# A change to a kernel

A Trainium2 kernel in raw Bass. Each change is traced through the code before it is run; then its result is given, and at the end why.

## The inputs

From the reference program:

~~~python
kernel_name = 'mk_gps_d1_gnn_r8_9b73bc'
~~~

The reference program's inputs, by name, type and shape:

~~~text
x: float32 [1250, 512]
src: int32 [21250]
dst: int32 [21250]
L0_gnn_gate_W: float32 [512, 4]
L0_gnn_gate_b: float32 [4]
L0_gnn_Wl: float32 [4, 2, 512, 512]
L0_gnn_bl: float32 [4, 2, 512]
L0_gnn_Wr: float32 [4, 2, 512, 512]
L0_mix_w_qkv: float32 [512, 1536]
L0_mix_w_out: float32 [512, 512]
L0_mix_b_out: float32 [512]
L0_ffn_gate_w: float32 [16, 512]
L0_ffn_expert_bias: float32 [16]
L0_ffn_shared_gate_up: float32 [1024, 512]
L0_ffn_shared_down: float32 [512, 512]
L0_ffn_expert_gate_up: float32 [16, 1024, 512]
L0_ffn_expert_down: float32 [16, 512, 512]
~~~

## The kernel

This version passes the check below. Parts that the changes do not touch are left out, as marked.

~~~python
import math
from contextlib import ExitStack
import concourse.bass as bass
from concourse import mybir
from concourse.alu_op_type import AluOpType as ALU
F32, F32R, BF16 = mybir.dt.float32, mybir.dt.float32r, mybir.dt.bfloat16
I16, I32, U32 = mybir.dt.int16, mybir.dt.int32, mybir.dt.uint32
ACT = mybir.ActivationFunctionType
AX = mybir.AxisListType
P = 128
N, D, E = 1250, 512, 21250
NT = math.ceil(N / P)
NP = NT * P
LAST = N - (NT - 1) * P
KD = D // P
CHUNKS = [(0, 428), (428, 426), (854, 426)]
EPS = 1e-5
ET = math.ceil(E / P)
EFULL = E // P
ETAIL = E - EFULL * P
WIN = 32
NW = NP // WIN
VISITS = 6
LONG = 3 * NW
ETP = ET + VISITS
KEY = 1312
WC = NT * WIN
PAIR_AFTER_Q = {2 * p + 1: p for p in range(6)}
PAIR_AFTER_KV = {i: 6 + i for i in range(NT)}
PAIR_AFTER_O = {2 * q + 1: 16 + q for q in range(4)}
GE = 4
HP = 4
VW = 130
NE, TOPK, FF = 16, 3, 512
GU = 2 * FF
ROUTED = (TOPK * N + NE * P) // P
TILES = NT + ROUTED
ROW = 528
GCOL, SCOL, TCOL = D, D + 4, D + 8
WB = GU // P + D // P
RB = 4
PREP_BANKS = (4, 6, 7)
DUMP = N
def program(nc, x, src, dst, gate_w, gate_b, wl, bl, wr, w_qkv, w_out, b_out, ffn_gate, ffn_bias,
            sh_gu, sh_dn, ex_gu, ex_dn, out):
    ctx = ExitStack()
    base = (nc.sbuf_base + 63) // 64 * 64
    def at(name, shape, dtype, offset):
        return nc.alloc_sbuf_tensor_at(name, shape, dtype, offset=base + offset)
    size = {F32: 4, F32R: 4, BF16: 2, I16: 2, I32: 4, U32: 4}
    place = [0]
    def here(name, shape, dtype):
        n = size[dtype]
        for s in shape[1:]:
            n *= s
        t = at(name, shape, dtype, place[0])
        place[0] += (n + 31) // 32 * 32
        assert base + place[0] <= nc.sbuf_usable_end, (name, place[0])
        return t
    ident = here("ident", [P, P], F32)
    ones_row = here("ones_row", [1, P], F32)
# ... lines 62 to 67 left out
    b1 = here("b1", [P, GE * KD], F32)
    bounds_i = here("bounds_i", [1, 3 * NW + 1], I32)
    ones_r = here("ones_r", [P, 2], F32R)
    fill = here("fill", [P, ROW], F32)
    place[0] = X0 = (place[0] + 255) // 256 * 256
    X = here("X", [P, NT, D], F32)
    XN = here("XN", [P, NT, D], F32)
    XT = here("XT", [P, KD, NP], F32)
    AT = here("AT", [P, NT, NP], I16)
    R0 = place[0]
    XN_L = at("XN_L", [P, NT, D], F32R, X0 + NT * D * 4)
    K = here("K", [P, NT, D], F32)
    V = here("V", [P, NT, HP, VW], F32)
    QT = here("QT", [P, KD, NP], F32)
    W0 = place[0]
    WQKV = here("WQKV", [P, KD, 3 * D], F32)
    WO = at("WO", [P, KD, D], F32, W0)
    expo = [here(f"expo{i}", [P, 512], F32) for i in range(2)]
    KVB = here("KVB", [P, HP, P], F32)
    KSB = here("KSB", [P, HP, P], F32)
# ... lines 88 to 105 left out
    place[0] = R0
# ... lines 107 to 114 left out
    row_f = here("row_f", [1, 3 * NW], F32)
    row_d = here("row_d", [1, NW], F32)
    place[0] = R0
    GT = here("GT", [P, KD, NP], F32)
    XN_H = at("XN_H", [P, NT, D], F32R, place[0])
    HT = here("HT", [P, KD, NP], F32)
    place[0] += 512
    W4 = [here(f"W{n}", [P, KD, D], F32) for n in ("l1", "r1", "l2", "r2")]
    b2 = here("b2", [1, D], F32)
    t1 = [here(f"t1_{i}", [P, D], F32) for i in range(2)]
    GH = here("GH", [P, NT, D], F32R)
    GL = at("GL", [P, NT, D], F32R, X0 + NT * D * 4)
    conv = [here(f"conv{i}", [P, NT, P], F32R) for i in range(2)]
    conv_low = here("conv_low", [P, NT, P], F32R)
    place[0] = X0 + NT * D * 4
    GUW = [here(f"GUW{s}", [P, 2, KD, GU], F32R) for s in "HL"]
    DNW = [here(f"DNW{s}", [P, 2, KD, D], F32R) for s in "HL"]
    raw = here("raw", [P, WB, D], F32)
# ... lines 133 to 146 left out
    XR = here("XR", [P, NT, ROW], F32)
# ... lines 148 to 158 left out
    M = here("M", [P, NT + 1, NE], F32)
# ... lines 160 to 167 left out
    upper = here("upper", [P, P], F32)
    ones2 = here("ones2", [P, P], F32)
    B = [ctx.enter_context(nc.psum_tensor(f"B{i}", [P, 512], F32)) for i in range(8)]
    slots = nc.dram_tensor("slots", [(TILES + 1) * P, ROW], F32, kind="Internal").ap()
    def sem(name):
        return ctx.enter_context(nc.semaphore(name))
    ready = {n: sem(n) for n in (
# ... lines 175 to 178 left out
        "at_pe", "den_done", "at_done", "o_pe", "o_done", "mix_setup",
        "hot_ready", "lhot_ready", "long_pe", "long_done", "at_ready", "win_pe", "win_done",
        "xn_h", "xn_l", "conv_done", "conv_l", "ag_low_pe", "ag_pe", "ag_inv", "ag_scaled", "ag_tpe", "ag_done",
        "h_pe", "h_done", "g_pe", "g_h", "g_done", "e_pe", "e_scaled", "e_gated", "e_done", "e_chain",
        "f_var", "f_std", "f_xn", "f_tpe", "f_tdone", "f_lg", "f_aff", "f_sel", "f_rank", "f_slots",
        "fill_made", "f_consts", "f_filled", "f_small", "f_placed", "f_shared", "f_base", "fgt_pe", "fgt_done",
        "prep_pe", "prep_h", "prep_l", "xg_in", "xt_tpe", "xt_h", "xt_l", "gate_pe", "up_pe",
        "sig_done", "hid_done", "h_tpe", "ht_h", "ht_l", "dn_pe", "y_done", "y_added", "y_free", "meta_done",
        "t_chain", "xg_read", "f_nt", "waited",
    )}
    w_in = [sem(f"w_in{i}") for i in range(4)]
    raw_in = [sem(f"raw_in{i}") for i in range(WB // RB)]
    S = ready
    block = ctx.enter_context(nc.Block())
    def cols(n):
        return slice(n * P, (n + 1) * P)
    def wait_first(eng, name, value):
        eng.wait_ge(S[name], value)
        eng.sem_inc(S["waited"], 1)
    def bank4(b):
        return B[b][:, :].rearrange("p (k n) -> p k n", k=KD)
    def experts(eng, tile):
        eng.wait_ge(S["f_nt"], 1)
        with eng.Fori(0, NE) as e:
            n = eng.value_load(nt_i[0:1, bass.ds(e, 1)], min_val=1, max_val=NT)
            tile(e, True)
            with eng.If(n > 1):
                with eng.Fori(1, n):
                    tile(e, False)
        n = eng.value_load(nt_i[0:1, NE:NE + 1], min_val=1, max_val=NT)
        with eng.Fori(0, n):
            tile(None, False)
    @block.sync
    def _(sp):
# ... lines 213 to 225 left out
        per = 8
# ... lines 227 to 230 left out
        sp.wait_ge(S["k_pe"], NT)
        sp.wait_ge(S["v_pe"], NT)
        sp.dma_start(WO[:, :, :], w_out.rearrange("(k p) n -> p k n", p=P)).then_inc(S["wqkv_in"], 16)
        mats = [wl[:, 0], wr[:, 0], wl[:, 1], wr[:, 1]]
        sp.wait_ge(S["o_pe"], NT)
        with sp.Fori(0, GE) as e:
            for m, (freed, per) in enumerate((("h_pe", 12), ("h_pe", 12), ("g_pe", NT), ("e_pe", NT))):
                sp.wait_ge(S[freed], e * per + 1)
                sp.dma_start(W4[m][:, :, :], mats[m][bass.ds(e, 1)].rearrange("o (k p) n -> p (o k) n", p=P)).then_inc(w_in[m], 16)
            sp.dma_start(b2[:, :], bl[bass.ds(e, 1), 1, :]).then_inc(w_in[3], 16)
        sp.wait_ge(S["e_done"], GE * NT + 2)
        sp.wait_ge(S["conv_done"], (GE + 1) * NT + 2)
        for r in range(WB // RB):
            w = sh_gu[r * RB * P:(r + 1) * RB * P, :] if r < 2 else sh_dn
            sp.dma_start(raw[:, r * RB:(r + 1) * RB, :], w.rearrange("(q p) d -> p q d", p=P)).then_inc(raw_in[r], 16)
# ... lines 246 to 250 left out
        sp.wait_ge(S["f_consts"], 1)
        sp.dma_start(slots[0:NP, :].rearrange("(t p) c -> p t c", p=P), XR[:, :, :]).then_inc(S["f_shared"], 16)
        def raw_blocks(e, r):
            w = ex_gu[bass.ds(e, 1), r * RB * P:(r + 1) * RB * P, :] if r < 2 else ex_dn[bass.ds(e, 1)]
            sp.dma_start(raw[:, r * RB:(r + 1) * RB, :], w.rearrange("o (q p) d -> p (o q) d", p=P)).then_inc(raw_in[r], 16)
# ... lines 256 to 262 left out
        def next_rows():
            g = sp.snap(tile_no, min_val=0, max_val=TILES - 1)
            sp.wait_ge(S["xt_tpe"], g + 1)
            sp.wait_ge(S["xg_read"], g + 1)
            sp.dma_start(xg[:, :], slots[bass.ds(g * P + P, P), :]).then_inc(S["xg_in"], 16)
            sp.reg_add(tile_no, tile_no, 1)
        sp.wait_ge(S["f_nt"], 1)
# ... lines 270 to 291 left out
    def _(pool):
        done = [0]
        def link(ins):
            done[0] += 1
            ins.then_inc(S["pool_chain"], 1)
            pool.wait_ge(S["pool_chain"], done[0])
# ... lines 298 to 301 left out
        link(pool.memset(e_raw[:, :, 1, :], 8191))
        pool.sem_inc(S["edge_fill"], 1)
        link(pool.memset(ones_r[:, :].bitcast(F32), 1.0))
        link(pool.memset(ident[:, :], 0.0))
        link(pool.affine_select(out=ident[:, :], in_=ident[:, :], compare_op=ALU.not_equal, fill=1.0,
                                base=0, pattern=[[-1, P]], channel_multiplier=1))
        link(pool.memset(valid[:, :], 1.0))
        link(pool.affine_select(out=valid[:, :], in_=valid[:, :], compare_op=ALU.is_ge, fill=0.0,
                                base=N - 1, pattern=[[-P, NT]], channel_multiplier=-1))
# ... lines 311 to 323 left out
        for e in range(GE):
            pool.dma_start(b1_rows[e * KD:(e + 1) * KD, :],
                           bl[e, 0].rearrange("(k p) -> k p", p=P)).then_inc(S["small_in"], 16)
        pool.dma_start(gw[:, :, :], gate_w.rearrange("(k p) n -> p k n", p=P)).then_inc(S["small_in"], 16)
        pool.dma_start(gb[:, :], gate_b.partition_broadcast(P)).then_inc(S["small_in"], 16)
# ... lines 329 to 340 left out
        for i in range(NT):
            pool.wait_ge(S["xn_h"], i + 1)
            pool.tensor_tensor(XN_L[:, i, :], XN[:, i, :], XN_H[:, i, :].bitcast(F32), ALU.subtract).then_inc(S["xn_l"], 1)
        pool.sem_inc(S["e_done"], 2)
        with pool.Fori(0, GE) as e:
            for i in range(NT):
                pool.wait_ge(S["e_gated"], e * NT + i + 3)
                pool.tensor_tensor(X[:, i, :], X[:, i, :], t1[i % 2][:, :], ALU.add).then_inc(S["e_done"], 1)
        pool.wait_ge(S["e_done"], GE * NT + 2)
        pool.wait_ge(S["conv_done"], (GE + 1) * NT + 2)
        link(pool.memset(XR[:, :, D:ROW], 0.0))
        pool.memset(XR[:, :, GCOL + TOPK:GCOL + TOPK + 1], 1.0)
        pool.iota(XR[:, :, SCOL + TOPK], pattern=[[P, NT]], base=0, channel_multiplier=1, **imprecise)
# ... lines 354 to 359 left out
        link(pool.affine_select(out=upper[:, :], in_=upper[:, :], compare_op=ALU.is_gt, fill=0.0,
                                base=0, pattern=[[1, P]], channel_multiplier=-1))
# ... lines 362 to 371 left out
        pool.reg_mov(tile_no, 0)
        def tile(scatter=None):
            g = pool.snap(tile_no, min_val=0, max_val=TILES - 1)
            if scatter is not None:
                r = P if scatter < NT - 1 else LAST
                for k in range(TOPK):
                    pool.indirect_dma_start(
                        out=slots, out_offset=bass.IndirectOffsetOnAxis(ap=sl_u[0:r, k, scatter:scatter + 1], axis=0),
                        in_=XR[0:r, scatter, :], in_offset=None).then_inc(S["f_placed"], 16)
            add_rows(g)
            pool.reg_add(tile_no, tile_no, 1)
        def add_rows(g):
            wait_first(pool, "y_done", g + 2)
            pool.indirect_dma_start(
                out=out, out_offset=bass.IndirectOffsetOnAxis(ap=y_tok[:, 0:1], axis=0),
                in_=y[:, :], in_offset=None, compute_op=ALU.add).then_inc(S["y_added"], 16)
            pool.wait_ge(S["y_added"], g * 16 + 16)
            pool.sem_inc(S["y_free"], 1)
# ... lines 390 to 397 left out
        add_rows(pool.snap(tile_no, min_val=NT + NE, max_val=TILES))
    @block.scalar
    def _(act):
# ... lines 401 to 409 left out
        def window_pair(p):
            for w in (2 * p, 2 * p + 1):
                act.wait_ge(S["win_pe"], w + 1)
                act.activation(AT[:, :, w * WIN:(w + 1) * WIN],
                               B[6 + w % 2][:, 0:WC].rearrange("p (a w) -> p a w", a=NT), ACT.Copy).then_inc(S["win_done"], 1)
# ... lines 415 to 422 left out
        for i in range(NT):
# ... lines 424 to 430 left out
            act.activation(V[:, i, :, 0:P], B[4 + i % 2][:, :].rearrange("p (h m) -> p h m", h=HP),
                           ACT.Copy).then_inc(S["v_done"], 1)
            window_pair(PAIR_AFTER_KV[i])
        act.wait_ge(S["kv_pe"], HP)
        for n in range(12):
# ... lines 436 to 439 left out
            else:
                act.wait_ge(S["at_done"], n - 1)
            act.activation(expo[n % 2][:, 0:w], B[2 + n % 2][:, 0:w], ACT.Copy, bias=1e-6).then_inc(S["den_done"], 1)
            if n < NT:
                act.activation(XN_H[:, n, :], XN[:, n, :], ACT.Copy).then_inc(S["xn_h"], 1)
        for i in sorted(PAIR_AFTER_O):
            window_pair(PAIR_AFTER_O[i])
        act.wait_ge(S["at_ready"], 1)
        for i in range(2):
            act.activation(conv[i][:, :, :], AT[:, :, cols(i)], ACT.Copy).then_inc(S["conv_done"], 1)
        for i in range(NT):
            act.wait_ge(S["ag_inv"], i + 1)
            if i >= 2:
                act.wait_ge(S["ag_tpe"], i - 1)
            act.activation(t1[i % 2][:, :], B[4 + i % 2][:, :], ACT.Copy, scale=inv_nat[:, i:i + 1]).then_inc(S["ag_scaled"], 1)
            act.activation(conv[i % 2][:, :, :], AT[:, :, cols((i + 2) % NT)], ACT.Copy).then_inc(S["conv_done"], 1)
        act.wait_ge(S["ag_tpe"], NT)
        act.sem_inc(S["h_done"], 2)
        act.wait_ge(S["small_in"], 16 * (GE + 3))
        with act.Fori(0, GE) as e:
            for n in range(12):
                (c, w), j = CHUNKS[n // KD], n % KD
                wait_first(act, "h_pe", e * 12 + n + 2)
                act.activation(HT[:, j, c:c + w], B[n % 2][:, 0:w], ACT.Relu,
                               bias=b1[:, bass.ds(e * KD + j, 1)]).then_inc(S["h_done"], 1)
            for i in range(NT):
                act.wait_ge(S["g_pe"], e * NT + i + 2)
                act.activation(GH[:, i, :], B[2 + i % 2][:, :], ACT.Copy).then_inc(S["g_h"], 1)
            for i in range(NT):
                act.wait_ge(S["e_pe"], e * NT + i + 2)
                act.wait_ge(S["e_done"], e * NT + i + 1)
                act.activation(t1[i % 2][:, :], B[4 + i % 2][:, :], ACT.Copy,
                               scale=inv_nat[:, i:i + 1]).then_inc(S["e_scaled"], 1)
                act.activation(conv[i % 2][:, :, :], AT[:, :, cols((i + 2) % NT)], ACT.Copy).then_inc(S["conv_done"], 1)
        act.wait_ge(S["f_var"], 1)
        act.activation(rstd[:, 1, :], rstd[:, 0, :], ACT.Sqrt).then_inc(S["f_std"], 1)
        act.preload_act_table(ACT.Sigmoid)
        for q in range(WB):
            act.wait_ge(S["prep_pe"], q + 1)
            dest = GUW[0][:, 0, :, cols(q)] if q < GU // P else DNW[0][:, 0, :, cols(q - GU // P)]
            act.activation(dest, bank4(PREP_BANKS[q % 3]), ACT.Copy).then_inc(S["prep_h"], 1)
            if 1 <= q <= NT:
                act.wait_ge(S["f_tpe"], q)
                act.activation(xft[(q - 1) % 2][:, :, :], bank4((q - 1) % 2), ACT.Copy).then_inc(S["f_tdone"], 1)
        act.wait_ge(S["xt_tpe"], 1)
        act.activation(xt[0][:, :, :], bank4(2), ACT.Copy).then_inc(S["xt_h"], 1)
        act.wait_ge(S["f_lg"], NT)
        act.activation(aff[:, :, :], B[3][:, 0:NT * NE].rearrange("p (t e) -> p t e", e=NE),
                       ACT.Sigmoid).then_inc(S["f_aff"], 1)
        def xt_high(n):
            act.wait_ge(S["xt_tpe"], n)
            act.activation(xt[0][:, :, :], bank4(2), ACT.Copy).then_inc(S["xt_h"], 1)
        act.sem_inc(S["y_done"], 1)
        tile_no = act.alloc_register("act_tile")
        act.reg_mov(tile_no, 0)
        def rows(g):
            act.wait_ge(S["dn_pe"], g + 1)
            act.wait_ge(S["meta_done"], g + 2)
            act.wait_ge(S["y_free"], g + 1)
            act.activation(y[:, :], B[5][:, :], ACT.Copy, scale=y_gate[:, 0:1]).then_inc(S["y_done"], 1)
        def tile(e, first):
            g = act.snap(tile_no, min_val=0, max_val=TILES - 1)
            par = None if e is None else (e + 1) & 1
            def blocks(*qs):
                for q in qs if first else ():
                    wait_first(act, "prep_pe", e * WB + (WB + q + 1))
                    if q < GU // P:
                        dest = GUW[0][:, bass.ds(par, 1), :, cols(q)]
                    else:
                        dest = DNW[0][:, bass.ds(par, 1), :, cols(q - GU // P)]
                    act.activation(dest.rearrange("p o k n -> p (o k) n"), bank4(PREP_BANKS[q % 3]),
                                   ACT.Copy).then_inc(S["prep_h"], 1)
# ... lines 512 to 523 left out
        rows(act.snap(tile_no, min_val=NT + NE, max_val=TILES))
    @block.vector
    def _(dve):
        done = [0]
        def link(ins):
            done[0] += 1
            ins.then_inc(S["chain"], 1)
            dve.wait_ge(S["chain"], done[0])
# ... lines 532 to 564 left out
        T = B[2][:, :].rearrange("p (g k t) -> p g k t", g=2, k=2)
# ... lines 566 to 612 left out
        def feature(n, dest, e_tile, bank, exp_sem, done_sem):
            dve.wait_ge(S[exp_sem], n + 1)
            link(dve.tensor_scalar(e_tile, e_tile, 1.0, None, ALU.min))
            dve.scalar_tensor_tensor(dest, bank, 0.0, e_tile, op0=ALU.max, op1=ALU.add).then_inc(S[done_sem], 1)
        def one_hots(slot, v, tile_col, window):
            dve.tensor_scalar(low1[:, slot, v, :], iota_low[:, :], lowT[:, tile_col], None, ALU.is_equal)
            return dve.tensor_scalar(key1[:, slot, v, :], iota_key[:, :], keyT[:, tile_col],
                                     neg_win[:, window], ALU.subtract, ALU.is_equal)
        def hot_pair(p):
            for w in (2 * p, 2 * p + 1):
                lo = dve.value_load(bounds_i[0:1, w:w + 1], min_val=0, max_val=ET - 1)
                if w >= 2:
                    dve.wait_ge(S["win_pe"], w - 1)
                for v in range(VISITS):
                    one_hots(w % 2, v, bass.ds(lo + v, 1), slice(w, w + 1)).then_inc(S["hot_ready"], 1)
# ... lines 628 to 656 left out
        with dve.If(long > 0):
            more = dve.alloc_register("dve_more")
            dve.reg_mov(more, 1)
            with dve.Fori(0, NW) as w:
                at = dve.value_load(bounds_i[0:1, bass.ds(w + NW, 1)], min_val=VISITS, max_val=ETP - 1)
                end = dve.value_load(bounds_i[0:1, bass.ds(w + 2 * NW, 1)], min_val=VISITS, max_val=ETP - 1)
                with dve.If(end > at):
                    with dve.Fori(at, end) as t:
                        m = dve.snap(more, min_val=1, max_val=NW * ET)
                        one_hots(0, 0, bass.ds(t, 1), bass.ds(w, 1)).then_inc(S["lhot_ready"], 1)
                        dve.wait_ge(S["long_pe"], m)
                        part = AT[:, :, bass.ds(w * WIN, WIN)]
# ... lines 669 to 673 left out
        def low_counts(n, i):
            with dve.If(long > 0):
                dve.wait_ge(S["conv_done"], n + 1)
                dve.wait_ge(S["ag_low_pe"], n + 1)
                dve.tensor_tensor(conv_low[:, :, :], AT[:, :, cols(i)], conv[i % 2][:, :, :].bitcast(F32), ALU.subtract)\
                    .then_inc(S["conv_l"], 1)
        for i in range(NT):
            low_counts(i, i)
            dve.wait_ge(S["ag_pe"], i + 1)
            link(dve.tensor_scalar(inv_nat[:, i:i + 1], B[2 + i % 2][:, 0:1], 1.0, None, ALU.max))
            dve.reciprocal(inv_nat[:, i:i + 1], inv_nat[:, i:i + 1]).then_inc(S["ag_inv"], 1)
            if i >= 1:
                dve.wait_ge(S["ag_tpe"], i)
                dve.tensor_copy(GT[:, :, cols(i - 1)], bank4((i - 1) % 2)).then_inc(S["ag_done"], 1)
        dve.wait_ge(S["ag_tpe"], NT)
        dve.tensor_copy(GT[:, :, cols(NT - 1)], bank4((NT - 1) % 2)).then_inc(S["ag_done"], 1)
        dve.sem_inc(S["g_done"], 2)
        dve.sem_inc(S["e_gated"], 2)
        with dve.Fori(0, GE) as e:
            for i in range(NT):
                dve.wait_ge(S["g_h"], e * NT + i + 1)
                dve.tensor_tensor(GL[:, i, :], B[2 + i % 2][:, :], GH[:, i, :].bitcast(F32), ALU.subtract).then_inc(S["g_done"], 1)
            for i in range(NT):
                low_counts(e * NT + (i + NT), i)
                dve.wait_ge(S["e_scaled"], e * NT + i + 1)
                dve.tensor_tensor(t1[i % 2][:, :], t1[i % 2][:, :], B[6 + i % 2][:, :], ALU.add).then_inc(S["e_chain"], 1)
                dve.wait_ge(S["e_chain"], e * NT + i + 1)
                dve.tensor_scalar(t1[i % 2][:, :], t1[i % 2][:, :], 0.0,
                                  coef[:, i, bass.ds(e, 1)], ALU.max, ALU.mult).then_inc(S["e_gated"], 1)
        dve.wait_ge(S["e_done"], GE * NT + 2)
        normalise(XR, "f_var", "f_std", "f_xn")
        def low_part(dest_l, dest_h, bank, done_sem):
            return dve.tensor_tensor(dest_l, bank, dest_h.bitcast(F32), ALU.subtract).then_inc(S[done_sem], 1)
        dve.wait_ge(S["fgt_pe"], 1)
        dve.tensor_copy(fgT[:, :, :], B[2][:, 0:KD * NE].rearrange("p (k e) -> p k e", e=NE)).then_inc(S["fgt_done"], 1)
# ... lines 709 to 712 left out
        STEPS = 8
        def gates(n, c):
            def step(k, ins):
                ins.then_inc(S["t_chain"], 1)
                dve.wait_ge(S["t_chain"], c + k)
# ... lines 718 to 789 left out
            def blocks(*qs):
                for q in qs if first else ():
                    dve.wait_ge(S["prep_h"], e * WB + (WB + q + 1))
                    ws, qq = (GUW, q) if q < GU // P else (DNW, q - GU // P)
                    pair = [w[:, bass.ds(par, 1), :, cols(qq)].rearrange("p o k n -> p (o k) n") for w in ws]
                    low_part(pair[1], pair[0], bank4(PREP_BANKS[q % 3]), "prep_l")
# ... lines 796 to 818 left out
    def _(pe):
        def product(bank, pairs, start=True, stop=True):
            todo = []
            for a, b in pairs:
                if isinstance(a, tuple):
                    todo += [(a[0], b[0]), (a[0], b[1]), (a[1], b[0])]
                else:
                    todo.append((a, b))
            for n, (a, b) in enumerate(todo):
                last = pe.matmul(bank, a, b, start=start and n == 0, stop=stop and n == len(todo) - 1)
            return last
        pe.wait_ge(S["edge_keys"], 1)
        pe.wait_ge(S["consts"], 1)
        T = B[2][:, :].rearrange("p (g k t) -> p g k t", g=2, k=2)
# ... lines 833 to 857 left out
        def window_pair(p):
            for w in (2 * p, 2 * p + 1):
                lo_h, b = w % 2, B[6 + w % 2][:, 0:WC]
                if w >= 2:
                    pe.wait_ge(S["win_done"], w - 1)
                for v in range(VISITS):
                    pe.wait_ge(S["hot_ready"], w * VISITS + v + 1)
                    last = pe.matmul(b, low1[:, lo_h, v, :], key1[:, lo_h, v, :], start=v == 0, stop=v == VISITS - 1)
                last.then_inc(S["win_pe"], 1)
# ... lines 867 to 926 left out
        def aggregate(n, i, bank, high, low, ones=None):
            def products(counts, parts, a, stop):
                for part in parts:
                    last = pe.matmul(bank, counts[:, a, :], part[:, a, :], start=False if started else True,
                                     stop=stop and part is parts[-1], skip_group_check=True)
                    started.append(1)
                return last
            started = []
            pe.wait_ge(S["conv_done"], n + 1)
            for a in range(NT - 1):
                products(conv[i % 2], (high, low), a, False)
            with pe.If(long > 0):
                pe.wait_ge(S["conv_l"], n + 1)
                for a in range(NT):
                    last = products(conv_low, (high,), a, False)
                if ones is None:
                    last.then_inc(S["ag_low_pe"], 1)
            if ones is not None:
                for a in range(NT):
                    pe.matmul(ones, conv[i % 2][:, a, :], ones_r[:, :], start=a == 0, stop=False, skip_group_check=True)
                with pe.If(long > 0):
                    for a in range(NT):
                        last = pe.matmul(ones, conv_low[:, a, :], ones_r[:, :], start=False, stop=False,
                                         skip_group_check=True)
                    last.then_inc(S["ag_low_pe"], 1)
            return products(conv[i % 2], (high, low), NT - 1, True)
        def transpose_rows_out(i):
            pe.wait_ge(S["ag_scaled"], i + 1)
            if i >= 2:
                pe.wait_ge(S["ag_done"], i - 1)
            for k in range(KD):
                last = pe.transpose(B[i % 2][:, cols(k)], t1[i % 2][:, cols(k)], ident[:, :])
            last.then_inc(S["ag_tpe"], 1)
        pe.wait_ge(S["xn_l"], NT)
        pe.sem_inc(S["ag_low_pe"], 1)
        for i in range(NT):
            if i < 2:
                pe.wait_ge(S["o_done"], NT - 1 + i)
            else:
                pe.wait_ge(S["ag_scaled"], i - 1)
            aggregate(i, i, B[4 + i % 2][:, :], XN_H, XN_L, ones=B[2 + i % 2][:, 0:2]).then_inc(S["ag_pe"], 1)
            if i >= 1:
                transpose_rows_out(i - 1)
        transpose_rows_out(NT - 1)
        pe.wait_ge(S["ag_done"], NT)
        pe.sem_inc(S["h_pe"], 1)
        pe.sem_inc(S["g_pe"], 1)
        pe.sem_inc(S["e_pe"], 1)
        with pe.Fori(0, GE) as e:
            for m in range(2):
                pe.wait_ge(w_in[m], e * 16 + 16)
            for n in range(12):
                (c, w), j = CHUNKS[n // KD], n % KD
                pe.wait_ge(S["h_done"], e * 12 + n + 1)
                product(B[n % 2][:, 0:w], [(W4[0][:, k, cols(j)], GT[:, k, c:c + w]) for k in range(KD)]
                        + [(W4[1][:, k, cols(j)], XT[:, k, c:c + w]) for k in range(KD)]).then_inc(S["h_pe"], 1)
            pe.wait_ge(S["h_done"], e * 12 + 14)
            pe.wait_ge(w_in[2], e * 16 + 16)
            for i in range(NT):
                pe.wait_ge(S["g_done"], e * NT + i + 1)
                product(B[2 + i % 2][:, :], [(HT[:, k, cols(i)], W4[2][:, k, :]) for k in range(KD)])\
                    .then_inc(S["g_pe"], 1)
            pe.wait_ge(S["g_done"], e * NT + NT + 2)
            pe.wait_ge(w_in[3], e * 32 + 32)
            for i in range(NT):
                pe.wait_ge(S["e_gated"], e * NT + i + 1)
                product(B[6 + i % 2][:, :], [(HT[:, k, cols(i)], W4[3][:, k, :]) for k in range(KD)]
                        + [(ones_row[:, :], b2[:, :])])
                aggregate(e * NT + (i + NT), i, B[4 + i % 2][:, :], GH, GL).then_inc(S["e_pe"], 1)
        pe.wait_ge(S["e_gated"], GE * NT + 2)
        pe.wait_ge(S["f_small"], 32)
        for k in range(KD):
# ... lines 999 to 1002 left out
        def weight_block(q):
            for k in range(KD):
                last = pe.transpose(B[PREP_BANKS[q % 3]][:, cols(k)], raw[:, q, cols(k)], ident[:, :])
            last.then_inc(S["prep_pe"], 1)
        def logits(i):
            pe.wait_ge(S["f_tdone"], i + 1)
            product(B[3][:, i * NE:(i + 1) * NE], [(xft[i % 2][:, k, :], fgT[:, k, :]) for k in range(KD)])\
                .then_inc(S["f_lg"], 1)
# ... lines 1011 to 1022 left out
        def transpose_rows(n):
            pe.wait_ge(S["xg_in"], n * 16)
            for k in range(KD):
                last = pe.transpose(B[2][:, cols(k)], xg[:, cols(k)], ident[:, :])
            last.then_inc(S["xt_tpe"], 1)
# ... lines 1028 to 1036 left out
        def split_product(bank, rows, weights, after):
            for k in range(KD):
                for n, (a, b) in enumerate(((0, 0), (0, 1), (1, 0))):
                    last = pe.matmul(bank, rows[a][:, k, :], weights[b](k), start=k == 0 and n == 0,
                                     stop=k == KD - 1 and n == 2)
                if k < KD - 1:
                    after(k)
            return last
        def down(g, after=lambda k: None):
            pe.wait_ge(S["ht_l"], g + 1)
            pe.wait_ge(S["y_done"], g + 1)
            par = pe.snap(previous, min_val=0, max_val=1)
            split_product(B[5][:, :], ht, [lambda k, w=w: w[:, bass.ds(par, 1), k, :].rearrange("p o n -> p (o n)")
                                           for w in DNW], after).then_inc(S["dn_pe"], 1)
            after(KD - 1)
# ... lines 1052 to 1055 left out
            def block(q):
                if first:
                    if q % RB == 0:
                        pe.wait_ge(raw_in[q // RB], e * 16 + 32)
                    pe.wait_ge(S["prep_l"], e * WB + (WB + q - 2))
                    weight_block(q)
# ... lines 1062 to 1079 left out
        down(pe.snap(tile_no, min_val=NT + NE, max_val=TILES))
    ctx.close()
_INS = ["x", "src", "dst", "L0_gnn_gate_W", "L0_gnn_gate_b", "L0_gnn_Wl", "L0_gnn_bl", "L0_gnn_Wr",
        "L0_mix_w_qkv", "L0_mix_w_out", "L0_mix_b_out", "L0_ffn_gate_w", "L0_ffn_expert_bias",
        "L0_ffn_shared_gate_up", "L0_ffn_shared_down", "L0_ffn_expert_gate_up", "L0_ffn_expert_down"]
def kernel(**inputs):
# ... lines 1086 to 1090 left out
    for name in _INS:
        a = np.ascontiguousarray(inputs[name])
        arrays[f"in_{name}"] = a
        args.append(nc.dram_tensor(f"in_{name}", a.shape, mybir.dt.from_np(a.dtype), kind="ExternalInput").ap())
    args.append(nc.dram_tensor("out_rows", (N + P, D), F32, kind="ExternalOutput").ap())
# ... lines 1096 to 1099 left out
~~~

## The check

Each version is built for the chip and then run in the instruction-level simulator with its race detector on. The run must end, and the outputs must be finite and agree with the reference within bounds. A version can fail by a data race, a semaphore race, a deadlock, NaN or inf, wrong values, a read of memory that it has not written, or a refusal by the build. The simulator fills memory that was never written with NaN and refuses most reads of bytes that still belong to an earlier tile.

## Change 1, to the kernel above

~~~diff
--- before.py
+++ after.py
@@ -15,6 +15,11 @@
 KD = D // P
 CHUNKS = [(0, 428), (428, 426), (854, 426)]
 EPS = 1e-5
+CW = CHUNKS[0][1]
+STEPS1 = len(CHUNKS) * 2 * KD
+RING = 4
+GRING = 3
+SLAB = (("WH", D), ("WL", D), ("XH", CW), ("XL", CW))
 ET = math.ceil(E / P)
 EFULL = E // P
 ETAIL = E - EFULL * P
@@ -68,6 +73,7 @@
     b1 = here("b1", [P, GE * KD], F32)
     bounds_i = here("bounds_i", [1, 3 * NW + 1], I32)
     ones_r = here("ones_r", [P, 2], F32R)
+    ones_k = here("ones_k", [1, P], F32R)
     fill = here("fill", [P, ROW], F32)
     place[0] = X0 = (place[0] + 255) // 256 * 256
     X = here("X", [P, NT, D], F32)
@@ -115,17 +121,28 @@
     row_f = here("row_f", [1, 3 * NW], F32)
     row_d = here("row_d", [1, NW], F32)
     place[0] = R0
-    GT = here("GT", [P, KD, NP], F32)
     XN_H = at("XN_H", [P, NT, D], F32R, place[0])
     HT = here("HT", [P, KD, NP], F32)
-    place[0] += 512
-    W4 = [here(f"W{n}", [P, KD, D], F32) for n in ("l1", "r1", "l2", "r2")]
-    b2 = here("b2", [1, D], F32)
-    t1 = [here(f"t1_{i}", [P, D], F32) for i in range(2)]
     GH = here("GH", [P, NT, D], F32R)
     GL = at("GL", [P, NT, D], F32R, X0 + NT * D * 4)
+    W = at("W", [P, 2, 2, KD, D], F32, place[0])
+    WR = here("WR", [P, 2, 2, KD, D], F32R)
+    b2 = [here(f"b2{s}", [1, D], t) for s, t in (("", F32), ("H", F32R), ("L", F32R))]
+    t1 = [here(f"t1_{i}", [P, D], F32) for i in range(2)]
+    conv0 = place[0]
     conv = [here(f"conv{i}", [P, NT, P], F32R) for i in range(2)]
     conv_low = here("conv_low", [P, NT, P], F32R)
+    graw = [here(f"graw{i}", [P, CW], F32) for i in range(GRING)]
+    slabs0 = place[0]
+    place[0] = conv0
+    slabs = [None, None] + [[here(f"slab{s}{i}", [P, n], F32R) for s, n in SLAB] for i in (2, 3)]
+    assert place[0] <= slabs0 - GRING * CW * 4 and slabs0 + 2 * (2 * D + 2 * CW) * 4 <= nc.sbuf_usable_end - base
+    place[0] = slabs0
+    slabs[0:2] = [[here(f"slab{s}{i}", [P, n], F32R) for s, n in SLAB] for i in (0, 1)]
+    place[0] = slabs0
+    hs = [[here(f"hs{s}{i}", [P, KD, P], F32R) for s in "HL"] for i in range(2)]
+    place[0] = slabs0
+    g_out = [here(f"g_out{i}", [P, KD, P], F32) for i in range(2)]
     place[0] = X0 + NT * D * 4
     GUW = [here(f"GUW{s}", [P, 2, KD, GU], F32R) for s in "HL"]
     DNW = [here(f"DNW{s}", [P, 2, KD, D], F32R) for s in "HL"]
@@ -168,6 +185,7 @@
     upper = here("upper", [P, P], F32)
     ones2 = here("ones2", [P, P], F32)
     B = [ctx.enter_context(nc.psum_tensor(f"B{i}", [P, 512], F32)) for i in range(8)]
+    gt = nc.dram_tensor("gt", [KD, P, NP], F32, kind="Internal").ap()
     slots = nc.dram_tensor("slots", [(TILES + 1) * P, ROW], F32, kind="Internal").ap()
     def sem(name):
         return ctx.enter_context(nc.semaphore(name))
@@ -179,14 +197,14 @@
         "at_pe", "den_done", "at_done", "o_pe", "o_done", "mix_setup",
         "hot_ready", "lhot_ready", "long_pe", "long_done", "at_ready", "win_pe", "win_done",
         "xn_h", "xn_l", "conv_done", "conv_l", "ag_low_pe", "ag_pe", "ag_inv", "ag_scaled", "ag_tpe", "ag_done",
-        "h_pe", "h_done", "g_pe", "g_h", "g_done", "e_pe", "e_scaled", "e_gated", "e_done", "e_chain",
+        "w1_in", "wl2_in", "wr2_in", "b2_in", "b2_split", "gt_out", "g_in", "slab_h", "slab_l", "l1_pe", "w2_h", "w2_l",
+        "hs_h", "hs_l", "h_done", "g_pe", "g_h", "g_done", "e_pe", "e_scaled", "e_gated", "e_done", "e_chain",
         "f_var", "f_std", "f_xn", "f_tpe", "f_tdone", "f_lg", "f_aff", "f_sel", "f_rank", "f_slots",
         "fill_made", "f_consts", "f_filled", "f_small", "f_placed", "f_shared", "f_base", "fgt_pe", "fgt_done",
         "prep_pe", "prep_h", "prep_l", "xg_in", "xt_tpe", "xt_h", "xt_l", "gate_pe", "up_pe",
         "sig_done", "hid_done", "h_tpe", "ht_h", "ht_l", "dn_pe", "y_done", "y_added", "y_free", "meta_done",
         "t_chain", "xg_read", "f_nt", "waited",
     )}
-    w_in = [sem(f"w_in{i}") for i in range(4)]
     raw_in = [sem(f"raw_in{i}") for i in range(WB // RB)]
     S = ready
     block = ctx.enter_context(nc.Block())
@@ -195,6 +213,12 @@
     def wait_first(eng, name, value):
         eng.wait_ge(S[name], value)
         eng.sem_inc(S["waited"], 1)
+    def hs_free(e, u):
+        if u < 2:
+            return "l1_pe", e * STEPS1 + (RING + STEPS1)
+        if u < NT + 2:
+            return "g_pe", e * NT + (u + 1)
+        return "e_pe", e * NT + (u - NT)
     def bank4(b):
         return B[b][:, :].rearrange("p (k n) -> p k n", k=KD)
     def experts(eng, tile):
@@ -231,15 +255,40 @@
         sp.wait_ge(S["k_pe"], NT)
         sp.wait_ge(S["v_pe"], NT)
         sp.dma_start(WO[:, :, :], w_out.rearrange("(k p) n -> p k n", p=P)).then_inc(S["wqkv_in"], 16)
-        mats = [wl[:, 0], wr[:, 0], wl[:, 1], wr[:, 1]]
+        def first_weights(e, half):
+            for m, t in enumerate((wl, wr)):
+                sp.dma_start(W[:, bass.ds(half, 1), m].rearrange("p o k n -> p (o k) n"),
+                             t[bass.ds(e, 1), 0].rearrange("o (k p) n -> p (o k) n", p=P)).then_inc(S["w1_in"], 16)
+        def second_weights(t, e, half, name):
+            sp.dma_start(W[:, bass.ds(half, 1), 1].rearrange("p o k n -> p (o k) n"),
+                         t[bass.ds(e, 1), 1].rearrange("o (k p) n -> p (o k) n", p=P)).then_inc(S[name], 16)
         sp.wait_ge(S["o_pe"], NT)
-        with sp.Fori(0, GE) as e:
-            for m, (freed, per) in enumerate((("h_pe", 12), ("h_pe", 12), ("g_pe", NT), ("e_pe", NT))):
-                sp.wait_ge(S[freed], e * per + 1)
-                sp.dma_start(W4[m][:, :, :], mats[m][bass.ds(e, 1)].rearrange("o (k p) n -> p (o k) n", p=P)).then_inc(w_in[m], 16)
-            sp.dma_start(b2[:, :], bl[bass.ds(e, 1), 1, :]).then_inc(w_in[3], 16)
+        first_weights(0, 0)
+        for i in range(NT):
+            sp.wait_ge(S["ag_done"], i + 1)
+            sp.dma_start(gt[:, :, cols(i)].rearrange("k p n -> p k n"), g_out[i % 2][:, :, :]).then_inc(S["gt_out"], 16)
+        sp.wait_ge(S["gt_out"], 16 * NT)
+        def expert_loads(e, last):
+            half = e & 1
+            for n in range(KD * len(CHUNKS)):
+                (c, w), k = CHUNKS[n // KD], n % KD
+                if n == GRING:
+                    sp.wait_ge(S["e_pe"], e * NT + 1)
+                    second_weights(wl, e, (e + 1) & 1, "wl2_in")
+                    sp.dma_start(b2[0][:, :], bl[bass.ds(e, 1), 1, :]).then_inc(S["b2_in"], 16)
+                before = (n - GRING) // KD * 2 * KD + (n - GRING) % KD
+                sp.wait_ge(S["slab_l"], e * STEPS1 + (STEPS1 + before + 1))
+                sp.dma_start(graw[n % GRING][:, 0:w], gt[k, :, c:c + w]).then_inc(S["g_in"], 16)
+            sp.wait_ge(S["slab_l"], e * STEPS1 + 2 * STEPS1)
+            second_weights(wr, e, half, "wr2_in")
+            if not last:
+                sp.wait_ge(S["g_pe"], e * NT + (NT + 2))
+                first_weights(e + 1, (e + 1) & 1)
+        with sp.Fori(0, GE - 1) as e:
+            expert_loads(e, False)
+        expert_loads(GE - 1, True)
         sp.wait_ge(S["e_done"], GE * NT + 2)
-        sp.wait_ge(S["conv_done"], (GE + 1) * NT + 2)
+        sp.wait_ge(S["conv_done"], (GE + 1) * NT)
         for r in range(WB // RB):
             w = sh_gu[r * RB * P:(r + 1) * RB * P, :] if r < 2 else sh_dn
             sp.dma_start(raw[:, r * RB:(r + 1) * RB, :], w.rearrange("(q p) d -> p q d", p=P)).then_inc(raw_in[r], 16)
@@ -302,6 +351,7 @@
         link(pool.memset(e_raw[:, :, 1, :], 8191))
         pool.sem_inc(S["edge_fill"], 1)
         link(pool.memset(ones_r[:, :].bitcast(F32), 1.0))
+        link(pool.memset(ones_k[:, :].bitcast(F32), 1.0))
         link(pool.memset(ident[:, :], 0.0))
         link(pool.affine_select(out=ident[:, :], in_=ident[:, :], compare_op=ALU.not_equal, fill=1.0,
                                 base=0, pattern=[[-1, P]], channel_multiplier=1))
@@ -347,7 +397,7 @@
                 pool.wait_ge(S["e_gated"], e * NT + i + 3)
                 pool.tensor_tensor(X[:, i, :], X[:, i, :], t1[i % 2][:, :], ALU.add).then_inc(S["e_done"], 1)
         pool.wait_ge(S["e_done"], GE * NT + 2)
-        pool.wait_ge(S["conv_done"], (GE + 1) * NT + 2)
+        pool.wait_ge(S["conv_done"], (GE + 1) * NT)
         link(pool.memset(XR[:, :, D:ROW], 0.0))
         pool.memset(XR[:, :, GCOL + TOPK:GCOL + TOPK + 1], 1.0)
         pool.iota(XR[:, :, SCOL + TOPK], pattern=[[P, NT]], base=0, channel_multiplier=1, **imprecise)
@@ -452,25 +502,67 @@
             if i >= 2:
                 act.wait_ge(S["ag_tpe"], i - 1)
             act.activation(t1[i % 2][:, :], B[4 + i % 2][:, :], ACT.Copy, scale=inv_nat[:, i:i + 1]).then_inc(S["ag_scaled"], 1)
-            act.activation(conv[i % 2][:, :, :], AT[:, :, cols((i + 2) % NT)], ACT.Copy).then_inc(S["conv_done"], 1)
+            if i + 2 < NT:
+                act.activation(conv[i % 2][:, :, :], AT[:, :, cols(i + 2)], ACT.Copy).then_inc(S["conv_done"], 1)
         act.wait_ge(S["ag_tpe"], NT)
-        act.sem_inc(S["h_done"], 2)
+        act.wait_ge(S["gt_out"], 16 * NT)
         act.wait_ge(S["small_in"], 16 * (GE + 3))
+        def h_tile(e, u):
+            wait_first(act, *hs_free(e, u))
+            act.activation(hs[u % 2][0][:, :, :], HT[:, :, cols(u % NT)], ACT.Copy).then_inc(S["hs_h"], 1)
         with act.Fori(0, GE) as e:
-            for n in range(12):
-                (c, w), j = CHUNKS[n // KD], n % KD
-                wait_first(act, "h_pe", e * 12 + n + 2)
-                act.activation(HT[:, j, c:c + w], B[n % 2][:, 0:w], ACT.Relu,
-                               bias=b1[:, bass.ds(e * KD + j, 1)]).then_inc(S["h_done"], 1)
+            half = act.snap(e & 1, min_val=0, max_val=1)
+            other = act.snap((e + 1) & 1, min_val=0, max_val=1)
+            def relu(c):
+                act.wait_ge(S["l1_pe"], e * STEPS1 + (RING + (c + 1) * 2 * KD))
+                at0, w = CHUNKS[c]
+                for j in range(KD):
+                    act.activation(HT[:, j, at0:at0 + w], B[4 * (c % 2) + j][:, 0:w], ACT.Relu,
+                                   bias=b1[:, bass.ds(e * KD + j, 1)]).then_inc(S["h_done"], 1)
+            act.wait_ge(S["w1_in"], e * 32 + 32)
+            act.wait_ge(S["e_pe"], e * NT + 1)
+            for n in range(STEPS1):
+                (c, w), k = CHUNKS[n // (2 * KD)], n % (2 * KD)
+                wh, _, xh, _ = slabs[n % RING]
+                wait_first(act, "l1_pe", e * STEPS1 + (n + 1))
+                act.activation(wh[:, :], W[:, bass.ds(half, 1), k // KD, k % KD, :].rearrange("p o n -> p (o n)"), ACT.Copy)
+                if k < KD:
+                    g = n // (2 * KD) * KD + k
+                    act.wait_ge(S["g_in"], e * (16 * KD * 3) + 16 * (g + 1))
+                    source = graw[g % GRING][:, 0:w]
+                else:
+                    source = XT[:, k - KD, c:c + w]
+                act.activation(xh[:, 0:w], source, ACT.Copy).then_inc(S["slab_h"], 1)
+                if n // (2 * KD) > 0 and k == 2:
+                    relu(n // (2 * KD) - 1)
+                if n == STEPS1 // 2 + KD:
+                    wait_first(act, "wl2_in", e * 16 + 16)
+                    act.activation(WR[:, bass.ds(other, 1), 0].rearrange("p o k n -> p (o k) n"),
+                                   W[:, bass.ds(other, 1), 1].rearrange("p o k n -> p (o k) n"), ACT.Copy).then_inc(S["w2_h"], 1)
+                    act.wait_ge(S["b2_in"], e * 16 + 16)
+                    act.activation(b2[1][:, :], b2[0][:, :], ACT.Copy).then_inc(S["w2_h"], 1)
+            relu(2)
+            act.wait_ge(S["h_done"], e * 12 + 12)
+            h_tile(e, 0)
             for i in range(NT):
-                act.wait_ge(S["g_pe"], e * NT + i + 2)
-                act.activation(GH[:, i, :], B[2 + i % 2][:, :], ACT.Copy).then_inc(S["g_h"], 1)
+                h_tile(e, i + 1)
+                act.wait_ge(S["g_pe"], e * NT + (i + 3))
+                act.activation(GH[:, i, :], B[4 + i % 2][:, :], ACT.Copy).then_inc(S["g_h"], 1)
+                if i < 2:
+                    act.activation(conv[i][:, :, :], AT[:, :, cols(i)], ACT.Copy).then_inc(S["conv_done"], 1)
+                if i == 4:
+                    wait_first(act, "wr2_in", e * 16 + 16)
+                    act.activation(WR[:, bass.ds(half, 1), 0].rearrange("p o k n -> p (o k) n"),
+                                   W[:, bass.ds(half, 1), 1].rearrange("p o k n -> p (o k) n"), ACT.Copy).then_inc(S["w2_h"], 1)
             for i in range(NT):
+                if i + 1 < NT:
+                    h_tile(e, NT + i + 1)
                 act.wait_ge(S["e_pe"], e * NT + i + 2)
                 act.wait_ge(S["e_done"], e * NT + i + 1)
-                act.activation(t1[i % 2][:, :], B[4 + i % 2][:, :], ACT.Copy,
+                act.activation(t1[i % 2][:, :], B[2 + i % 2][:, :], ACT.Copy,
                                scale=inv_nat[:, i:i + 1]).then_inc(S["e_scaled"], 1)
-                act.activation(conv[i % 2][:, :, :], AT[:, :, cols((i + 2) % NT)], ACT.Copy).then_inc(S["conv_done"], 1)
+                if i + 2 < NT:
+                    act.activation(conv[i % 2][:, :, :], AT[:, :, cols(i + 2)], ACT.Copy).then_inc(S["conv_done"], 1)
         act.wait_ge(S["f_var"], 1)
         act.activation(rstd[:, 1, :], rstd[:, 0, :], ACT.Sqrt).then_inc(S["f_std"], 1)
         act.preload_act_table(ACT.Sigmoid)
@@ -677,23 +769,55 @@
                 dve.wait_ge(S["ag_low_pe"], n + 1)
                 dve.tensor_tensor(conv_low[:, :, :], AT[:, :, cols(i)], conv[i % 2][:, :, :].bitcast(F32), ALU.subtract)\
                     .then_inc(S["conv_l"], 1)
+        def rows_out(i):
+            dve.wait_ge(S["ag_tpe"], i + 1)
+            if i >= 2:
+                dve.wait_ge(S["gt_out"], 16 * (i - 1))
+            dve.tensor_copy(g_out[i % 2][:, :, :], bank4(i % 2)).then_inc(S["ag_done"], 1)
         for i in range(NT):
             low_counts(i, i)
             dve.wait_ge(S["ag_pe"], i + 1)
             link(dve.tensor_scalar(inv_nat[:, i:i + 1], B[2 + i % 2][:, 0:1], 1.0, None, ALU.max))
             dve.reciprocal(inv_nat[:, i:i + 1], inv_nat[:, i:i + 1]).then_inc(S["ag_inv"], 1)
             if i >= 1:
-                dve.wait_ge(S["ag_tpe"], i)
-                dve.tensor_copy(GT[:, :, cols(i - 1)], bank4((i - 1) % 2)).then_inc(S["ag_done"], 1)
-        dve.wait_ge(S["ag_tpe"], NT)
-        dve.tensor_copy(GT[:, :, cols(NT - 1)], bank4((NT - 1) % 2)).then_inc(S["ag_done"], 1)
+                rows_out(i - 1)
+        rows_out(NT - 1)
         dve.sem_inc(S["g_done"], 2)
         dve.sem_inc(S["e_gated"], 2)
+        dve.sem_inc(S["slab_l"], STEPS1)
+        def rest(dest, source, high):
+            return dve.tensor_tensor(dest, source, high.bitcast(F32), ALU.subtract)
+        def second_rest(half, n):
+            dve.wait_ge(S["w2_h"], n)
+            place = [t[:, bass.ds(half, 1), m].rearrange("p o k n -> p (o k) n") for t, m in ((WR, 1), (W, 1), (WR, 0))]
+            rest(*place).then_inc(S["w2_l"], 1)
+        def h_tile(e, u):
+            dve.wait_ge(S["hs_h"], e * (2 * NT) + (u + 1))
+            rest(hs[u % 2][1][:, :, :], HT[:, :, cols(u % NT)], hs[u % 2][0][:, :, :]).then_inc(S["hs_l"], 1)
         with dve.Fori(0, GE) as e:
+            half = dve.snap(e & 1, min_val=0, max_val=1)
+            other = dve.snap((e + 1) & 1, min_val=0, max_val=1)
+            for n in range(STEPS1):
+                (c, w), k = CHUNKS[n // (2 * KD)], n % (2 * KD)
+                wh, wlo, xh, xlo = slabs[n % RING]
+                dve.wait_ge(S["slab_h"], e * STEPS1 + (n + 1))
+                rest(wlo[:, :], W[:, bass.ds(half, 1), k // KD, k % KD, :].rearrange("p o n -> p (o n)"), wh[:, :])
+                source = graw[(n // (2 * KD) * KD + k) % GRING][:, 0:w] if k < KD else XT[:, k - KD, c:c + w]
+                rest(xlo[:, 0:w], source, xh[:, 0:w]).then_inc(S["slab_l"], 1)
+                if n == STEPS1 // 2 + KD:
+                    second_rest(other, e * 3 + 1)
+                    dve.wait_ge(S["w2_h"], e * 3 + 2)
+                    rest(b2[2][:, :], b2[0][:, :], b2[1][:, :]).then_inc(S["w2_l"], 1)
+            h_tile(e, 0)
             for i in range(NT):
+                h_tile(e, i + 1)
                 dve.wait_ge(S["g_h"], e * NT + i + 1)
-                dve.tensor_tensor(GL[:, i, :], B[2 + i % 2][:, :], GH[:, i, :].bitcast(F32), ALU.subtract).then_inc(S["g_done"], 1)
+                rest(GL[:, i, :], B[4 + i % 2][:, :], GH[:, i, :]).then_inc(S["g_done"], 1)
+                if i == 4:
+                    second_rest(half, e * 3 + 3)
             for i in range(NT):
+                if i + 1 < NT:
+                    h_tile(e, NT + i + 1)
                 low_counts(e * NT + (i + NT), i)
                 dve.wait_ge(S["e_scaled"], e * NT + i + 1)
                 dve.tensor_tensor(t1[i % 2][:, :], t1[i % 2][:, :], B[6 + i % 2][:, :], ALU.add).then_inc(S["e_chain"], 1)
@@ -968,31 +1092,49 @@
             if i >= 1:
                 transpose_rows_out(i - 1)
         transpose_rows_out(NT - 1)
+        def parts(a, b):
+            return (a[0], b[0]), (a[0], b[1]), (a[1], b[0])
         pe.wait_ge(S["ag_done"], NT)
-        pe.sem_inc(S["h_pe"], 1)
-        pe.sem_inc(S["g_pe"], 1)
+        pe.sem_inc(S["l1_pe"], RING)
+        pe.sem_inc(S["g_pe"], 2)
         pe.sem_inc(S["e_pe"], 1)
         with pe.Fori(0, GE) as e:
-            for m in range(2):
-                pe.wait_ge(w_in[m], e * 16 + 16)
-            for n in range(12):
-                (c, w), j = CHUNKS[n // KD], n % KD
-                pe.wait_ge(S["h_done"], e * 12 + n + 1)
-                product(B[n % 2][:, 0:w], [(W4[0][:, k, cols(j)], GT[:, k, c:c + w]) for k in range(KD)]
-                        + [(W4[1][:, k, cols(j)], XT[:, k, c:c + w]) for k in range(KD)]).then_inc(S["h_pe"], 1)
-            pe.wait_ge(S["h_done"], e * 12 + 14)
-            pe.wait_ge(w_in[2], e * 16 + 16)
+            half = pe.snap(e & 1, min_val=0, max_val=1)
+            other = pe.snap((e + 1) & 1, min_val=0, max_val=1)
+            pe.wait_ge(S["e_gated"], e * NT + 2)
+            for n in range(STEPS1):
+                chunk, k = n // (2 * KD), n % (2 * KD)
+                c, w = CHUNKS[chunk]
+                whi, wlo, xhi, xlo = slabs[n % RING]
+                if chunk == 2 and k == 0:
+                    pe.wait_ge(S["h_done"], e * 12 + 4)
+                pe.wait_ge(S["slab_l"], e * STEPS1 + (STEPS1 + n + 1))
+                for j in range(KD):
+                    for m, (a, b) in enumerate(parts((whi[:, cols(j)], wlo[:, cols(j)]), (xhi[:, 0:w], xlo[:, 0:w]))):
+                        last = pe.matmul(B[4 * (chunk % 2) + j][:, 0:w], a, b, start=k == 0 and m == 0,
+                                         stop=k == 2 * KD - 1 and m == 2)
+                last.then_inc(S["l1_pe"], 1)
+            def with_weights(bank, u, which, stop):
+                pe.wait_ge(S["hs_l"], e * (2 * NT) + (u + 1))
+                for k in range(KD):
+                    rows = [t[:, k, :] for t in hs[u % 2]]
+                    weights = [WR[:, bass.ds(which, 1), m, k, :].rearrange("p o n -> p (o n)") for m in range(2)]
+                    for m, (a, b) in enumerate(parts(rows, weights)):
+                        last = pe.matmul(bank, a, b, start=k == 0 and m == 0, stop=stop and k == KD - 1 and m == 2)
+                return last
+            pe.wait_ge(S["h_done"], e * 12 + 8)
+            pe.wait_ge(S["w2_l"], e * 3 + 1)
             for i in range(NT):
                 pe.wait_ge(S["g_done"], e * NT + i + 1)
-                product(B[2 + i % 2][:, :], [(HT[:, k, cols(i)], W4[2][:, k, :]) for k in range(KD)])\
-                    .then_inc(S["g_pe"], 1)
+                with_weights(B[4 + i % 2][:, :], i, other, True).then_inc(S["g_pe"], 1)
             pe.wait_ge(S["g_done"], e * NT + NT + 2)
-            pe.wait_ge(w_in[3], e * 32 + 32)
+            pe.wait_ge(S["w2_l"], e * 3 + 3)
             for i in range(NT):
                 pe.wait_ge(S["e_gated"], e * NT + i + 1)
-                product(B[6 + i % 2][:, :], [(HT[:, k, cols(i)], W4[3][:, k, :]) for k in range(KD)]
-                        + [(ones_row[:, :], b2[:, :])])
-                aggregate(e * NT + (i + NT), i, B[4 + i % 2][:, :], GH, GL).then_inc(S["e_pe"], 1)
+                with_weights(B[6 + i % 2][:, :], NT + i, half, False)
+                for m in range(2):
+                    pe.matmul(B[6 + i % 2][:, :], ones_k[:, :], b2[1 + m][:, :], start=False, stop=m == 1)
+                aggregate(e * NT + (i + NT), i, B[2 + i % 2][:, :], GH, GL).then_inc(S["e_pe"], 1)
         pe.wait_ge(S["e_gated"], GE * NT + 2)
         pe.wait_ge(S["f_small"], 32)
         for k in range(KD):
~~~

### Trace

1. Inventory, in diff order.
 - Constants: CW=428, STEPS1=24, RING=4, GRING=3.
 - `ones_k`: a new F32R row.
 - Layout: GT leaves SBUF. XN_H and HT share R0. `W` (F32) and `WR` (F32R) alias. b2 becomes three rows. conv moves under slabs 2 and 3. graw, slabs 0 and 1, `hs` and `g_out` follow.
 - DRAM `gt` is added, and new semaphores replace `h_pe` and `w_in`.
 - SP: stores `g_out`, reloads graw, loads weights in halves of `W`.
 - Pool: memset of `ones_k`, conv_done totals of (GE+1)*NT.
 - ACT, DVE, PE: layer 1 in 24 slab steps on banks 0-7; layer 2 from `hs` on banks 4/5 and 6/7, aggregation on 2/3.

2. Space. From R0: HT 20480, GH 20480, W/WR 32768, b2 6144, t1 4096, so conv0 = R0+83968. conv plus conv_low take 15360. graw takes 3*1728 = 5184, since 1712 rounds up to 1728. One slab set is 2048+2048+1728+1728 = 7552, so slabs 2 and 3 end at conv0+15104, below graw at +15360. Slabs 0 and 1 add 15104. The end is X0+87040+119616 = X0+206656. With 208 KiB usable (212992), 6336 bytes remain for X0 and base. The printed constants take about 4256; lines 62 to 67 are left out, so the total cannot be formed. Nothing printed shows an overflow.

3. Does the new XN_H address hit live data? XN_H now lies on K. ACT writes it after `act.wait_ge(S["kv_pe"], HP)`, when the contraction over token rows has consumed K. W half 0 covers R0+40960..57344, the V tail and QT; its load follows `o_pe >= NT`. conv now lies over expo, KVB and KSB, and is written after `at_ready`. The mixing lines are partly hidden; the printed order gives no conflict.

4. W aliasing, e=0: first weights in half 0; wl2 in `W[1,1]`, its rounded copy in `WR[1,0]`, and DVE rewrites slot 1 with the remainder in place. wr2 enters `W[0,1]` after `slab_l >= 48`, all 24 steps done, so `W[0,0]` is free for its high part. At e=1, first weights for half 1 wait for `g_pe >= 12`, every layer-2 left product of e=0. wl2 at e=1 goes to half 0 after `e_pe >= 11`, every aggregate of e=0. The halves are guarded.

5. Slab ring. ACT step n waits for `l1_pe >= 24e+n+1` with a start of 4: n=4 needs 5, so step 0 is finished. n=0 at e=1 needs 25, step 20 of e=0, the same slot. `slab_h` rides the second ACTIVATE, and ScalarE is strict FIFO. Slabs 0 and 1 cover g_out; ACT waits for all 160 of `gt_out` first. Slabs 2 and 3 cover conv; ACT waits for `e_pe >= 10e+1`. Both closed.

6. Layer-1 banks. Chunks 0, 1, 2 use banks 0-3, 4-7, 0-3. PE at chunk 2 waits for `h_done >= 12e+4`; relu(0) is issued at ACT step 10 after l1_pe reaches 12, so steps 0 to 7 are complete and no cycle forms. Layer 2 needs `h_done >= 12e+8`, which frees banks 4-7. At the expert's start `e_gated >= 10e+2` frees 2, 3, 6 and 7. No bank is shared without a wait.

7. hs ring. u=2 waits for `g_pe >= 10e+3`, product 0 under the start of 2. u=11 waits for 10e+12, product 9. u=12 waits for `e_pe >= 10e+2`, aggregate 0 and the product before it. The counts per expert are 20 `hs_h` and 20 `hs_l`. HT is rewritten only after `e_pe >= 10e+1`. Correct.

8. Conversion counts: 2+8 = 10 before the loop, 2+8 per expert, 50 in all, equal to (GE+1)*NT. The expert's aggregates ask for n+1 from 11; the first conv there is the 11th. `w2_h` and `w2_l` advance by 3 per expert and are awaited at 3e+1 and 3e+3. PE reads the b2 rows after 3e+3. `ones_k` is memset by Pool on its chain in the early setup.

9. Does the graw slot wait guard reuse? n=0 gives before = -8+1 = -7, a wait of 24e+18, step 17 of the previous expert, the user of load 9 (slot 0). n=3 gives 24e+25, step 0. n=11 gives before 8, step 8, load 4's... 11-3=8 is a load index, (8//4)*8+0 = 16, so the wait is 24e+41, step 16, load 8, slot 2. Reuse is right.

10. Is a load's arrival properly identified? SP issues loads 0, 1, 2 on one semaphore: `.then_inc(S["g_in"], 16)` with no wait for one another's completion. ACT then does `act.wait_ge(S["g_in"], e * (16 * KD * 3) + 16 * (g + 1))`: at e=0, g=0 it asks for 16 while three DMAs may be adding toward 48. The Trainium skill's DMA page states that each participating engine posts its own +1, that completion is not FIFO per issuing engine, and that with two DMAs in flight on one semaphore a wait at 16*(k+1) can pass before DMA k has fully landed. Increments of load 1 can therefore meet the wait for load 0. Nothing between the loads orders them: the `slab_l` waits for n=0,1,2 are already met by DVE's `sem_inc` of 24. Slot reuse does not help.

11. The same on `gt_out`. DVE copy 2 waits for `gt_out >= 16*(i-1)` = 16 to reuse `g_out[0]`. SP issues store 1 after `ag_done >= 2`, without waiting for store 0. Copy 1 precedes copy 2, so stores 0 and 1 can both be in flight at that wait; store 1's increments can help to reach 16 while store 0 still reads `g_out[0]`. The final wait at 160 covers every store and is sound; the waits from i=2 to 9 are not.

12. Other DMA waits: `w1_in` is awaited at the full 32 for its pair, and the next pair follows consumption. `wl2_in`, `wr2_in` and `b2_in` have one transfer in flight each. The unchanged code keeps a semaphore per slot in `raw_in`, and paces `xg_in` by `xt_tpe`. Only `gt_out` and `g_in` break that form.

13. Progress: SP issues wl2 before load 3, ahead of ACT's step 16, and wr2 after all 24 slabs, ahead of ACT's i=4; no cycle appears.

14. Weighing. Buffers, banks and counts close. The partial waits on a semaphore shared by concurrent DMAs remain, present on every expert; `gt_out` is met first, in the aggregation, then `g_in`. A race detector that does not take DMAs of one queue as finishing in order should report a wait that different increments can meet. The forecast is a semaphore race; the residual chance of a pass rests on the detector treating one queue's completions as ordered.

Verdict before the run: it fails with a semaphore race (chance of passing: 27 in 100).

### Result

The version failed with a semaphore race.

~~~text
SemaphoreRace: DVE (I-5402) waits for semaphore $158 gt_out >= 16, which can be met by SP (I-216) (incremented it to 16) and also by SP (I-218) (incremented it to 32): on hardware the wait may pass after either.
~~~

## Trying a fix

Step 11 found it: DVE's wait for `gt_out >= 16` is rows_out(2), and SP's I-216 and I-218 are stores 0 and 1, both possibly in flight. Step 10 has the same slip on `g_in`. Repair: one semaphore per buffer slot, since each slot's reuse is already ordered.

~~~diff
--- before.py
+++ after.py
@@ -198,5 +198,6 @@
         "hot_ready", "lhot_ready", "long_pe", "long_done", "at_ready", "win_pe", "win_done",
         "xn_h", "xn_l", "conv_done", "conv_l", "ag_low_pe", "ag_pe", "ag_inv", "ag_scaled", "ag_tpe", "ag_done",
-        "w1_in", "wl2_in", "wr2_in", "b2_in", "b2_split", "gt_out", "g_in", "slab_h", "slab_l", "l1_pe", "w2_h", "w2_l",
+        "w1_in", "wl2_in", "wr2_in", "b2_in", "b2_split", "gt_out0", "gt_out1", "g_in0", "g_in1", "g_in2",
+        "slab_h", "slab_l", "l1_pe", "w2_h", "w2_l",
         "hs_h", "hs_l", "h_done", "g_pe", "g_h", "g_done", "e_pe", "e_scaled", "e_gated", "e_done", "e_chain",
         "f_var", "f_std", "f_xn", "f_tpe", "f_tdone", "f_lg", "f_aff", "f_sel", "f_rank", "f_slots",
@@ -267,6 +268,7 @@
         for i in range(NT):
             sp.wait_ge(S["ag_done"], i + 1)
-            sp.dma_start(gt[:, :, cols(i)].rearrange("k p n -> p k n"), g_out[i % 2][:, :, :]).then_inc(S["gt_out"], 16)
-        sp.wait_ge(S["gt_out"], 16 * NT)
+            sp.dma_start(gt[:, :, cols(i)].rearrange("k p n -> p k n"), g_out[i % 2][:, :, :]).then_inc(S[f"gt_out{i % 2}"], 16)
+        for s in range(2):
+            sp.wait_ge(S[f"gt_out{s}"], 16 * (NT // 2))
         def expert_loads(e, last):
             half = e & 1
@@ -279,5 +281,5 @@
                 before = (n - GRING) // KD * 2 * KD + (n - GRING) % KD
                 sp.wait_ge(S["slab_l"], e * STEPS1 + (STEPS1 + before + 1))
-                sp.dma_start(graw[n % GRING][:, 0:w], gt[k, :, c:c + w]).then_inc(S["g_in"], 16)
+                sp.dma_start(graw[n % GRING][:, 0:w], gt[k, :, c:c + w]).then_inc(S[f"g_in{n % GRING}"], 16)
             sp.wait_ge(S["slab_l"], e * STEPS1 + 2 * STEPS1)
             second_weights(wr, e, half, "wr2_in")
@@ -506,5 +508,6 @@
                 act.activation(conv[i % 2][:, :, :], AT[:, :, cols(i + 2)], ACT.Copy).then_inc(S["conv_done"], 1)
         act.wait_ge(S["ag_tpe"], NT)
-        act.wait_ge(S["gt_out"], 16 * NT)
+        for s in range(2):
+            act.wait_ge(S[f"gt_out{s}"], 16 * (NT // 2))
         act.wait_ge(S["small_in"], 16 * (GE + 3))
         def h_tile(e, u):
@@ -529,5 +532,5 @@
                 if k < KD:
                     g = n // (2 * KD) * KD + k
-                    act.wait_ge(S["g_in"], e * (16 * KD * 3) + 16 * (g + 1))
+                    act.wait_ge(S[f"g_in{g % GRING}"], e * (16 * KD) + 16 * (g // GRING + 1))
                     source = graw[g % GRING][:, 0:w]
                 else:
@@ -773,5 +776,5 @@
             dve.wait_ge(S["ag_tpe"], i + 1)
             if i >= 2:
-                dve.wait_ge(S["gt_out"], 16 * (i - 1))
+                dve.wait_ge(S[f"gt_out{i % 2}"], 16 * (i // 2))
             dve.tensor_copy(g_out[i % 2][:, :, :], bank4(i % 2)).then_inc(S["ag_done"], 1)
         for i in range(NT):
~~~

Store i+2 follows `ag_done`, hence DVE's wait for store i; load g+3 follows `slab_l`, hence ACT's wait for load g. Each slot then has one transfer in flight. The ten stores split into 80 per semaphore, and twelve loads per expert give 64 per slot. Three more semaphores are needed, and the allocated total is partly hidden. A fault in the later expert phases, never reached by this run, is the larger risk. Chance of passing: 77 in 100.

The patched version passed the check.

The run confirms that both splits together pass the check; neither was run alone, so `g_in` is not shown separately to have failed, and the patched version was not run on a chip. The patch cures the fault: every partial wait now counts transfers of its own slot. Two stores and three graw loads may still be in flight together, so it gives up no overlap, only three semaphores.

## Why change 1 failed

Where DMAs each add 16 to one semaphore, as here, an increment that a wait did not count is safe only when it is ordered after the wait or after the increments that the wait counted. Store 1 is issued once copy 1 is done, and DVE makes copy 1 before that wait; nothing completes store 0 before store 1 either. So neither order holds, and the skill page cited in step 10 agrees. Before the change DVE copied into `GT` in SBUF, with no store to await.

A chip could be harmed too: DVE could overwrite `g_out[0]` while store 0 still reads it (not run).

The trace in hindsight. Step 11 decided it. Step 10's `g_in` fault has the same form; the message does not name it, and the patched version splits it into three semaphores, so it is absent there.

Step 9's first reading of n=11 (before 8, step 8) is wrong and is corrected to 16 in the same step. Step 14's "present on every expert" holds for `g_in` alone, since the `gt_out` waits all come before the expert loop.

Step 3 rested partly on left-out mixing lines and step 2 on an unformed total; the patched version leaves that layout unchanged and passes in the simulator. The doubt in step 14 about one queue's completions is settled: the checker does not treat them as ordered.

To carry over. When a change streams DMAs through a ring of buffers and a consumer waits for one transfer's share of a running count, check whether every later transfer on that semaphore is ordered after that wait, or after the completion of the transfers that the wait counts. If one is ordered after neither, the wait does not identify its transfer: add one of these orders, wait for the total of all that may be in flight, or give each slot a semaphore where the slot's reuse already gives such an order.
